# A change to a kernel

A Trainium2 kernel in raw Bass. Each change is traced through the code before it is run; then its result is given, and at the end why.

## The inputs

From the reference program:

~~~python
kernel_name = 'mk_xattn_ffn_d1_seqx_r8_34cb50'
~~~

The reference program's inputs, by name, type and shape:

~~~text
x: float32 [4, 256, 256]
ctx_1024: float32 [4, 256, 128]
L0_xattn_in_proj_w: float32 [256, 128]
L0_xattn_conv_w: float32 [256, 4]
L0_xattn_conv_b: float32 [256]
L0_xattn_x_proj_w: float32 [40, 256]
L0_xattn_dt_proj_w: float32 [256, 8]
L0_xattn_dt_proj_b: float32 [256]
L0_xattn_A_log: float32 [256, 16]
L0_xattn_D: float32 [256]
L0_ffn_gate_w: float32 [1024, 256]
L0_ffn_gate_b: float32 [1024]
L0_ffn_val_w: float32 [1024, 256]
L0_ffn_val_b: float32 [1024]
L0_ffn_out_w: float32 [256, 1024]
L0_ffn_out_b: float32 [256]
~~~

## The kernel

This version passes the check below. Parts that the changes do not touch are left out, as marked.

~~~python
from contextlib import ExitStack
import concourse.bass as bass
from concourse import mybir
F32 = mybir.dt.float32
BF16 = mybir.dt.bfloat16
I32 = mybir.dt.int32
ALU = mybir.AluOpType
ACT = mybir.ActivationFunctionType
AX = mybir.AxisListType
P = 128
B, L, DM, DI = 4, 256, 128, 256
G, BG = 2, 2
EH, LB = DI // P, L // P
NS, DR, TAPS = 16, 8, 4
GT = BG * LB
W = BG * L
HID = 4 * DI
HT = HID // P
BANK = 512
CH = HID // BANK
MAGIC = 12582912.0
RSQRT_SEED = float(0x5F3759DF)
EPS = 1e-5
FLOOR = 1e-5
QMAX = 127.0
NDR = 3
NST = 3
NWS = 4
UNITS = NS * EH
CROW = P
BIAS_AT = (20, 21, 25, 26, 30, 31)
SPLIT = 96
def work_tiles():
    order = ["ctx0", "conv0", "conv1", "xproj", "dtw", "xc00", "xc01", "proj0", "pre00", "pre01",
             "ctx1", "xc10", "xc11", "z0", "z1", "z2", "z3", "proj1", "pre10", "pre11", "wsum"]
    order += [f"w{m}{k}" for m in "gvo" for k in range(4)]
    for g in range(G):
        order += [f"acol{g}", f"q{g}0", f"q{g}1"]
        order += [f"gate{g}{t}{c}" for t in range(GT) for c in range(CH)]
        order += [f"val{g}{t}{c}" for t in range(GT) for c in range(CH)]
        for t in range(GT):
            order += [f"gt{g}{t}{k}" for k in range(CH)] + [f"out{g}{t}"]
    return {name: (i % 2, i // 2) for i, name in enumerate(order)}
def block_program(nc, x, ctx, in_proj_w, conv_w, conv_b, x_proj_w, dt_proj_w, dt_proj_b, A_log, D,
                  gate_w, gate_b, val_w, val_b, out_w, out_b, out):
    TILE = work_tiles()
    stack = ExitStack()
    with stack:
        def sb(name, shape, dt=F32):
            return stack.enter_context(nc.sbuf_tensor(name, shape, dt))
        def pb(name, shape, dt=F32):
            return stack.enter_context(nc.psum_tensor(name, shape, dt))
        def sem(name):
            return stack.enter_context(nc.semaphore(name))
        ident = sb("ident", [P, P])
        ones = sb("ones", [P, P])
        pick = sb("pick", [CROW, 2 * NS], BF16)
        sel = sb("sel", [CROW, 2 * NS, P], BF16)
        ctx_in = sb("ctx_in", [P, B * LB, DM])
        x_in = sb("x_in", [P, B * LB, DI])
        inproj = sb("inproj", [P, EH, DM])
        convw = sb("convw", [P, EH, TAPS])
        convb = sb("convb", [P, EH])
        xproj = sb("xproj", [DR + 2 * NS, DI])
        dtw = sb("dtw", [P, EH, DR])
# ... lines 66 to 76 left out
        wtapT = sb("wtapT", [P, TAPS, EH, P])
        ctxT = sb("ctxT", [P, G, BG, L + TAPS - 1])
# ... lines 79 to 81 left out
        proj = sb("proj", [CROW, W])
        split_hi = sb("split_hi", [CROW, W], BF16)
        split_mid = sb("split_mid", [CROW, W], BF16)
        cparts = sb("cparts", [CROW, G, W], BF16)
        bsb = sb("bsb", [P, 2, W])
        pre = sb("pre", [P, 2, W])
        mag = sb("mag", [P, 2, W])
        lnw = sb("lnw", [P, 2, W])
# ... lines 90 to 93 left out
        drive = sb("drive", [P, NDR, EH, W])
        state = sb("state", [P, NST, W])
# ... lines 96 to 99 left out
        xhat = sb("xhat", [P, B * LB, DI])
        szT = sb("szT", [P, G, GT, DI])
        wabs = sb("wabs", [P, 4])
        wgam = sb("wgam", [P, 4])
        wrec = sb("wrec", [P, 4])
        junk = xhat[:].rearrange("p t d -> p (t d)")
        gwT = sb("gwT", [P, 2, HID], BF16)
        vwT = sb("vwT", [P, 2, HID], BF16)
        owT = sb("owT", [P, HT, DI], BF16)
        grow = sb("grow", [SPLIT, HID], BF16)
        vrow = sb("vrow", [SPLIT, HID], BF16)
        bpart = wtapT[:].rearrange("p k h e -> p (k h e)").bitcast(BF16)[0:SPLIT].rearrange("p (m n) -> p m n", m=2)
# ... lines 112 to 117 left out
        acol = sb("acol", [SPLIT, W], BF16)
        qT = sb("qT", [P, 2, W], BF16)
        gv = wstage[:, 0:2].rearrange("p a b -> p (a b)").rearrange("p (t h) -> p t h", t=GT)
        gT = sb("gT", [P, 2, HT, P], BF16)
        fin = wtap[:].rearrange("p k h e -> p (k h e)").rearrange("p (t d) -> p t d", t=GT)
        work = [pb(f"work{i}", [P, BANK]) for i in range(2)]
        decay = [pb(f"decay{i}", [P, BANK]) for i in range(2)]
        bwide = pb("bwide", [P, BANK])
        cwide = pb("cwide", [P, BANK])
        ysum = pb("ysum", [P, GT, DI])
        s_first, s_small = sem("in_proj_and_taps_loaded"), sem("small_inputs_loaded")
        s_ctx = [sem(f"ctx_loaded{g}") for g in range(G)]
        s_x = [sem(f"x_loaded{g}") for g in range(G)]
        s_w, s_bias = sem("weights_loaded"), sem("biases_loaded")
        s_out = sem("out_stored")
        s_pool, s_dve, s_act = sem("pool_chain"), sem("dve_chain"), sem("act_chain")
        s_ident, s_const = sem("ident_ready"), sem("constants_ready")
        full = [sem(f"work_full{i}") for i in range(2)]
        read = [sem(f"work_read{i}") for i in range(2)]
        s_wtap = sem("wtap_ready")
        s_xhat = sem("xhat_ready")
        s_cparts = sem("cparts_ready")
# ... lines 140 to 142 left out
        s_decay = sem("decay_ready")
        s_forget = sem("first_decays_zero")
        s_sel = sem("selector_ready")
        s_bwide, s_bsb = sem("bwide_ready"), sem("bsb_ready")
        s_drive = sem("drive_ready")
        s_scan = sem("scan_done")
        s_cwide = sem("cwide_ready")
        s_wst = sem("wstate_ready")
# ... lines 151 to 159 left out
        def wait_full(eng, name):
            bank, k = TILE[name]
            eng.wait_ge(full[bank], k + 1)
            return work[bank]
        def release(ins, name):
            ins.then_inc(read[TILE[name][0]], 1)
        def wait_read(eng, name):
            bank, k = TILE[name]
            eng.wait_ge(read[bank], k + 1)
        @block.sync
        def _(sp):
# ... lines 171 to 180 left out
            row = lambda v, n: v.rearrange("(a n) -> a n", a=1).to_broadcast([n, v.shape[0]])
            sp.dma_start(gbias[:], row(gate_b, SPLIT)).then_inc(s_bias, 16)
            sp.dma_start(vbias[:], row(val_b, SPLIT)).then_inc(s_bias, 16)
            sp.dma_start(obias[:], row(out_b, P)).then_inc(s_bias, 16)
            out_v = out.rearrange("b (c p) d -> p (b c) d", p=P)
            for k in range(G * GT):
                sp.wait_ge(s_fin, k + 1)
                sp.dma_start(out_v[:, k], fin[:, k % GT]).then_inc(s_out, 16)
            sp.wait_ge(s_out, 16 * G * GT)
        @block.gpsimd
        def _(pool):
            done = [0]
            def link(ins):
                done[0] += 1
                ins.then_inc(s_pool, 1)
                pool.wait_ge(s_pool, done[0])
# ... lines 197 to 201 left out
            link(nc.gpsimd.memset(pick[:], 0.0))
            for j in range(1, 4):
                link(nc.gpsimd.affine_select(out=pick[:], in_=pick[:], compare_op=ALU.not_equal, fill=1.0,
                                             base=-32 * j, pattern=[[-1, 2 * NS]], channel_multiplier=1))
            nc.gpsimd.memset(ones[:], 1.0)
            nc.gpsimd.memset(apart[:], 0.0)
            nc.gpsimd.memset(cparts[:], 0.0).then_inc(s_const, 1)
            def skip_terms(g):
                for eh in range(EH):
# ... lines 211 to 215 left out
            def scan_drive(m):
                if m % NS == 0:
                    pool.wait_ge(s_du, EH * (m // NS + 1))
                pool.wait_ge(s_bsb, m + 1)
                if m >= NDR:
                    pool.wait_ge(s_scan, EH * (m - NDR + 1))
                nc.gpsimd.tensor_tensor(drive[:, m % NDR], du[:, m // NS],
                                        bsb[:, m % 2].unsqueeze(1).to_broadcast([P, EH, W]),
                                        ALU.mult).then_inc(s_drive, 1)
            def scale_biases():
                pool.wait_ge(s_bias, 48)
                pool.wait_ge(s_wrec, 1)
                for m, v in enumerate((gbias, vbias)):
                    nc.gpsimd.tensor_scalar(v[:], v[:], wrec[0:SPLIT, m:m + 1], 1.0,
                                            ALU.mult, ALU.mult).then_inc(s_bpool, 1)
            def bias_rest(k):
                for m, v in enumerate((gbias, vbias)):
                    pool.wait_ge(s_bact, 2 * k + m + 1)
                    nc.gpsimd.tensor_tensor(v[:], v[:], bpart[:, m], ALU.subtract).then_inc(s_bpool, 1)
            def residual(g):
                pool.wait_ge(s_x1, g + 1)
                if g:
                    pool.wait_ge(s_fin, GT * g)
                for t in range(GT):
                    last = nc.gpsimd.tensor_tensor(x1b[:, t], x1[:, t], obias[:], ALU.add)
                last.then_inc(s_x1b, 1)
            for g in range(G):
                for n in range(NS):
                    scan_drive(g * NS + n)
                    if g == 0 and n == 4:
                        skip_terms(1)
                    if g == 0 and n == 8:
                        scale_biases()
                    if g == 0 and n == 12:
                        bias_rest(0)
                    if g == 0 and n == 14:
                        bias_rest(1)
                    if g == 1 and n == 2:
                        residual(0)
            residual(1)
        @block.scalar
        def _(act):
            done = [0]
            def link(ins):
                done[0] += 1
                ins.then_inc(s_act, 1)
                act.wait_ge(s_act, done[0])
# ... lines 263 to 274 left out
                release(nc.scalar.activation(wtapT[:, 2 * k:2 * k + 2].rearrange("p k h e -> p (k h e)"), t[:],
                                             ACT.Copy), f"conv{k}")
            act.wait_ge(s_const, 1)
            nc.scalar.activation(sel[:], pick[:].unsqueeze(2).to_broadcast([CROW, 2 * NS, P]),
                                 ACT.Copy).then_inc(s_sel, 1)
            t = wait_full(act, "xproj")
            v = t[:, 0:EH * 64].rearrange("p (h k) -> p h k", h=EH)
            for j in range(1, 4):
# ... lines 283 to 286 left out
            def channels(g):
                for eh in range(EH):
                    t = wait_full(act, f"xc{g}{eh}")
                    release(nc.scalar.activation(u[:, g, eh], t[:], ACT.Silu, bias=convb[:, eh:eh + 1]), f"xc{g}{eh}")
            def projections(g):
                t = wait_full(act, f"proj{g}")
                if g:
                    act.wait_ge(s_cparts, g)
                release(nc.scalar.activation(proj[:], t[0:CROW, :], ACT.Copy), f"proj{g}")
            def pre_delta(g, eh):
                t = wait_full(act, f"pre{g}{eh}")
                if g:
                    act.wait_ge(s_du, EH * (g - 1) + eh + 1)
                nc.scalar.activation(mag[:, eh], t[:], ACT.Abs, bias=dtb[:, eh:eh + 1])
                release(nc.scalar.activation(pre[:, eh], t[:], ACT.Identity, bias=dtb[:, eh:eh + 1]), f"pre{g}{eh}")
            def exp_ln(g, eh):
                wait_read(act, f"pre{g}{eh}")
                link(nc.scalar.activation(mag[:, eh], mag[:, eh], ACT.Exp, scale=-1.0))
                nc.scalar.activation(lnw[:, eh], mag[:, eh], ACT.Ln, bias=1.0).then_inc(s_expln, 1)
            def spread_b(m):
                act.wait_ge(s_bwide, m + 1)
                if m >= 2:
                    act.wait_ge(s_drive, m - 1)
                nc.scalar.activation(bsb[:, m % 2], bwide[:], ACT.Copy).then_inc(s_bsb, 1)
            def gates(k):
                t = wait_full(act, f"z{k}")
                g, b = divmod(k, BG)
                release(nc.scalar.activation(szT[:, g, b * LB:(b + 1) * LB].rearrange("p c e -> p (c e)"), t[:],
                                             ACT.Silu), f"z{k}")
            def decays(i):
# ... lines 317 to 319 left out
                    act.wait_ge(s_du, EH * g + eh + 1)
                if i == 0:
                    act.wait_ge(s_forget, 1)
                if i >= 2:
                    act.wait_ge(s_scan, i - 1)
                v = decay[i % 2][:].rearrange("p (b l) -> p b l", b=BG)
                d = delta[:, g, eh].rearrange("p (b l) -> p b l", b=BG)
                nc.scalar.activation(v[:, :, 1:L], d[:, :, 1:L], ACT.Exp,
                                     scale=aneg[:, eh, n:n + 1]).then_inc(s_decay, 1)
            def weight_sum(m):
                if m == 0:
                    act.wait_ge(s_w, 48)
                else:
                    act.wait_ge(s_wabs, m)
                nc.scalar.activation(junk, (gw, vw, ow)[m].rearrange("p a b -> p (a b)"), ACT.Abs,
                                     accum_out=wabs[:, m:m + 1]).then_inc(s_wabs, 1)
            def weight_round(m):
                act.wait_ge(s_wrec, 1)
                v = (gw, vw, ow)[m].rearrange("p a b -> p (a b)")
                nc.scalar.activation(v, v, ACT.Copy, bias=MAGIC, scale=wrec[:, m:m + 1]).then_inc(s_wmag, 1)
# ... lines 340 to 364 left out
            def ffn_silu(g, t, c):
                name = f"gate{g}{t}{c}"
                bank = wait_full(act, name)
                if t == 0 and c == 0:
                    act.wait_ge(s_deq, g + 1)
                release(nc.scalar.activation(gv[:, t, c * BANK:(c + 1) * BANK], bank[:], ACT.Silu,
                                             scale=gam[:, 2, t:t + 1]), name)
            def ffn_hidden(g, step):
                t, k = divmod(step, 3)
                if k == CH:
                    return
                name = f"gt{g}{t}{k}"
                bank = wait_full(act, name)
                release(nc.scalar.activation(gT[:, t % 2, 4 * k:4 * k + 4].rearrange("p h t -> p (h t)"), bank[:],
                                             ACT.Copy, bias=-MAGIC), name)
            act.wait_ge(s_small, 16 * 6)
            channels(0)
            projections(0)
# ... lines 383 to 386 left out
            link(nc.scalar.activation(aneg[:], aneg[:], ACT.Copy, scale=-1.0))
            exp_ln(0, 0)
            exp_ln(0, 1)
            spread_b(0)
            spread_b(1)
            for j in range(UNITS):
                decays(j)
                if j == 1:
                    channels(1)
                    for k in range(B):
                        gates(k)
                    spread_b(2)
                if j % EH == 0 and j:
                    spread_b(j // EH + 2)
                if j == 6:
                    projections(1)
                if j == 8:
                    pre_delta(1, 0)
                if j == 9:
                    exp_ln(1, 0)
                if j == 10:
                    pre_delta(1, 1)
                if j == 11:
                    exp_ln(1, 1)
                if j in (4, 5, 7):
                    weight_sum(min(j - 4, 2))
                if j in (15, 16, 17):
                    weight_round(j - 15)
                if 20 <= j < 32:
                    weight_rows((j - 20) // 4, (j - 20) % 4)
                if j in BIAS_AT:
                    bias_part(*divmod(BIAS_AT.index(j), 2))
            for j in range(UNITS):
                decays(UNITS + j)
                if j % EH == 0 and UNITS + j < 2 * UNITS - 2 * EH:
                    spread_b((UNITS + j) // EH + 2)
                if j == 2:
                    ffn_columns(0)
                if j == 6:
                    for k in range(GT * CH):
                        ffn_silu(0, k // CH, k % CH)
                if 17 <= j < 29:
                    ffn_hidden(0, j - 17)
            ffn_columns(1)
            for k in range(GT * CH):
                ffn_silu(1, k // CH, k % CH)
            for k in range(12):
                ffn_hidden(1, k)
        @block.vector
        def _(dve):
            done = [0]
            def link(ins):
                done[0] += 1
                ins.then_inc(s_dve, 1)
                dve.wait_ge(s_dve, done[0])
# ... lines 442 to 473 left out
            def context(g):
                t = wait_full(dve, f"ctx{g}")
                release(nc.vector.tensor_copy(ctxT[:, g, :, TAPS - 1:],
                                              t[:].rearrange("p (b l) -> p b l", b=BG)), f"ctx{g}")
# ... lines 478 to 499 left out
            def scan(i):
                dve.wait_ge(s_decay, i + 1)
                dve.wait_ge(s_drive, i // EH + 1)
                if i >= NST:
                    dve.wait_ge(s_wst, i - NST + 1)
                nc.vector.tensor_tensor_scan(state[:, i % NST], decay[i % 2][:], drive[:, i // EH % NDR, i % EH], 0.0,
                                             ALU.mult, ALU.add).then_inc(s_scan, 1)
            def weigh(i):
                dve.wait_ge(s_scan, i + 1)
                dve.wait_ge(s_cwide, i // EH + 1)
                if i >= NWS:
                    dve.wait_ge(s_ysum, i - NWS + 1)
                nc.vector.tensor_tensor(wstate[:, i % NWS], state[:, i % NST], cwide[:],
                                        ALU.mult).then_inc(s_wst, 1)
# ... lines 514 to 527 left out
            def weight_scales():
                t = wait_full(dve, "wsum")
                release(nc.vector.tensor_scalar(wgam[:, 0:3], t[:, 0:3], 1.0 / (DI * HID), FLOOR, ALU.mult, ALU.max),
                        "wsum")
                wait_read(dve, "wsum")
                nc.vector.reciprocal(wrec[:, 0:3], wgam[:, 0:3]).then_inc(s_wrec, 1)
            def clip_weights(m):
                dve.wait_ge(s_wmag, m + 1)
                v = wstage[:, m]
                nc.vector.tensor_scalar(v, v, MAGIC + 1.0, MAGIC - 1.0, ALU.min, ALU.max).then_inc(s_wclip, 1)
# ... lines 538 to 563 left out
            def ffn_value(g, t, c):
                name = f"val{g}{t}{c}"
                bank = wait_full(dve, name)
                wait_read(dve, f"gate{g}{t}{c}")
                v = gv[:, t, c * BANK:(c + 1) * BANK]
                release(nc.vector.scalar_tensor_tensor(v, bank[:], gam[:, 3, t:t + 1], v, ALU.mult, ALU.mult), name)
# ... lines 570 to 590 left out
            deltas(0, 0)
            deltas(0, 1)
            context(1)
            for j in range(UNITS):
                scan(j)
                if j:
                    weigh(j - 1)
                if j == 8:
                    split_c(1)
                if j in (11, 13):
                    deltas(1, (j - 11) // 2)
                if j == 12:
                    weight_scales()
                if j in (17, 19, 21):
                    clip_weights((j - 17) // 2)
            weigh(UNITS - 1)
            for j in range(UNITS):
                scan(UNITS + j)
                if j:
                    weigh(UNITS + j - 1)
                if j == 0:
                    gate_and_add(0)
                    ffn_input(0)
                if 9 <= j < 17:
                    t, c = divmod(j - 9, CH)
                    ffn_value(0, t, c)
                    if c == CH - 1:
                        ffn_quantise(0, t)
                if j >= 20 and j % 3 == 2:
                    ffn_output(0, (j - 20) // 3)
            weigh(2 * UNITS - 1)
            gate_and_add(1)
            ffn_input(1)
            for t in range(GT):
                for c in range(CH):
                    ffn_value(1, t, c)
                ffn_quantise(1, t)
            for t in range(GT):
                ffn_output(1, t)
        @block.tensor
        def _(pe):
            def work_tile(name):
                bank, k = TILE[name]
                if k:
                    pe.wait_ge(read[bank], k)
                return work[bank]
            def fill(ins, name):
                ins.then_inc(full[TILE[name][0]], 1)
            def turn(dst, src, **flags):
                return nc.tensor.matmul(dst, lhsT=src, rhs=ident[0:src.shape[0], 0:src.shape[0]], start=True,
                                        stop=True, is_transpose=True, **flags)
            def context(g):
                name = f"ctx{g}"
                t = work_tile(name)
                pe.wait_ge(s_ctx[g], 16)
                for k in range(GT):
                    last = turn(t[:, k * P:(k + 1) * P], ctx_in[:, g * GT + k])
                fill(last, name)
# ... lines 649 to 661 left out
            t = work_tile("xproj")
# ... lines 663 to 665 left out
            t = work_tile("dtw")
# ... lines 667 to 669 left out
            def convolve(g):
                if g == 0:
                    pe.wait_ge(s_const, 1)
                    wait_read(pe, "conv1")
                wait_read(pe, f"ctx{g}")
                for eh in range(EH):
                    name = f"xc{g}{eh}"
                    t = work_tile(name)
                    for k in range(TAPS):
                        last = nc.tensor.matmul(t[:], lhsT=wtapT[:, k, eh], rhs=ctxT[:, g, :, k:k + L],
                                                start=k == 0, stop=k == TAPS - 1)
                    fill(last, name)
            def project(g):
                name = f"proj{g}"
# ... lines 684 to 707 left out
            def add_to_y(src, g, eh, start):
                for k in range(GT):
                    last = nc.tensor.matmul(ysum[:, k, eh * P:(eh + 1) * P], lhsT=src[:, k * P:(k + 1) * P],
                                            rhs=ident[:], start=start and k % LB == 0, stop=True,
                                            is_transpose=True, skip_group_check=True)
                return last
            def skips(g):
                if g:
                    pe.wait_ge(s_gated, g)
                for eh in range(EH):
                    pe.wait_ge(s_skip, EH * g + eh + 1)
                    add_to_y(skip[:, g, eh], g, eh, eh == 0)
            def spread_b(m):
                if m % NS == 0:
                    pe.wait_ge(s_cparts, m // NS + 1)
                if m == 0:
                    pe.wait_ge(s_sel, 1)
                if m:
                    pe.wait_ge(s_bsb, m)
                nc.tensor.matmul(bwide[:], lhsT=sel[:, m % NS], rhs=cparts[:, m // NS], start=True,
                                 stop=True).then_inc(s_bwide, 1)
            def spread_c(m):
                if m:
                    pe.wait_ge(s_wst, EH * m)
                nc.tensor.matmul(cwide[:], lhsT=sel[:, NS + m % NS], rhs=cparts[:, m // NS], start=True,
                                 stop=True).then_inc(s_cwide, 1)
            def sum_step(i):
                g, j = divmod(i, UNITS)
                pe.wait_ge(s_wst, i + 1)
                add_to_y(wstate[:, i % NWS], g, j % EH, False).then_inc(s_ysum, 1)
            def scan_step(i):
                m = i // EH
                if i % EH == 0 and m + 2 < G * NS:
                    spread_b(m + 2)
                if i % EH == 0 and m:
                    spread_c(m)
                if i == UNITS + 1:
                    skips(1)
                if i:
                    sum_step(i - 1)
            def weight_sum():
                t = work_tile("wsum")
                pe.wait_ge(s_wabs, 3)
                fill(nc.tensor.matmul(t[:, 0:3], lhsT=ones[:], rhs=wabs[:, 0:3], start=True, stop=True), "wsum")
            def weight_rows(m, k):
# ... lines 753 to 799 left out
            def ffn_output(g, t):
                name = f"out{g}{t}"
                bank = work_tile(name)
                wait_read(pe, f"gt{g}{t}{CH - 1}")
                for h in range(HT):
                    last = nc.tensor.matmul(bank[:, 0:DI], lhsT=gT[:, t % 2, h], rhs=owT[:, h], start=h == 0,
                                            stop=h == HT - 1)
                fill(last, name)
            def ffn_step(g, j):
                if j == 2:
                    ffn_columns(g)
                if j == 5:
                    ffn_product(g, 0, 0, "gate")
                    ffn_product(g, 0, 1, "gate")
                if j == 6:
                    for k in range(2, GT * CH):
                        ffn_product(g, k // CH, k % CH, "gate")
                if 8 <= j < 16:
                    ffn_product(g, (j - 8) // CH, j % CH, "val")
                if 16 <= j < 28:
                    t, k = divmod(j - 16, 3)
                    if k < 2:
                        ffn_hidden(g, t, k)
                    else:
                        ffn_output(g, t)
            convolve(0)
            project(0)
            pre_delta(0, 0)
            pre_delta(0, 1)
            context(1)
            spread_b(0)
            spread_c(0)
            spread_b(1)
            convolve(1)
            for k in range(B):
                gates(k)
            skips(0)
            for j in range(UNITS):
                scan_step(j)
                if j == 4:
                    project(1)
                if j in (6, 7):
                    pre_delta(1, j - 6)
                if j == 9:
                    weight_sum()
                if 19 <= j < 31:
                    weight_rows((j - 19) // 4, (j - 19) % 4)
            for j in range(UNITS):
                scan_step(UNITS + j)
                ffn_step(0, j)
            sum_step(2 * UNITS - 1)
            for j in range(2, UNITS):
                ffn_step(1, j)
_INS = ["x", "ctx_1024", "L0_xattn_in_proj_w", "L0_xattn_conv_w", "L0_xattn_conv_b", "L0_xattn_x_proj_w",
        "L0_xattn_dt_proj_w", "L0_xattn_dt_proj_b", "L0_xattn_A_log", "L0_xattn_D", "L0_ffn_gate_w",
        "L0_ffn_gate_b", "L0_ffn_val_w", "L0_ffn_val_b", "L0_ffn_out_w", "L0_ffn_out_b"]
def kernel(**inputs):
# ... lines 857 to 861 left out
    for name in _INS:
        a = np.ascontiguousarray(inputs[name])
        arrays[f"in_{name}"] = a
        args.append(nc.dram_tensor(f"in_{name}", a.shape, mybir.dt.from_np(a.dtype), kind="ExternalInput").ap())
    args.append(nc.dram_tensor("out_0", (B, L, DI), F32, kind="ExternalOutput").ap())
# ... lines 867 to 870 left out
~~~

## The check

Each version is built for the chip and then run in the instruction-level simulator with its race detector on. The run must end, and the outputs must be finite and agree with the reference within bounds. A version can fail by a data race, a semaphore race, a deadlock, NaN or inf, wrong values, a read of memory that it has not written, or a refusal by the build. The simulator fills memory that was never written with NaN and refuses most reads of bytes that still belong to an earlier tile. The race detector takes semaphore waits and drains, with what follows from them, as order. Queue order serves between TensorE's matmuls and transposes, except in the row-tile case below; on another engine it does not order a compute instruction's write after an earlier compute instruction's read, whatever the distance. It also counts as data races, when nothing orders them, two engines on one PSUM bank and 32-partition quadrant, reads included; two matmuls from different row tiles of one tiling mode into one bank and quadrant; and two Pool instructions in which different Q7 cores both read or both write the same 16 partitions, the cores being counted from each operand's start partition. A wait on an engine's compute instruction covers its earlier compute instructions. Most reads of SBUF or PSUM bytes last written under another tensor's name are refused, padding included.

## Change 1, to the kernel above

~~~diff
--- before.py
+++ after.py
@@ -24,23 +24,44 @@
 FLOOR = 1e-5
 QMAX = 127.0
 NDR = 3
+ND = 3
+NB = 2
+NBB = 3
+PERIOD = 7
 NST = 3
 NWS = 4
 UNITS = NS * EH
 CROW = P
-BIAS_AT = (20, 21, 25, 26, 30, 31)
+ACT_WSUM = (3, 5, 7)
+ACT_ROUND = (18, 22, 24)
+ACT_BIAS = (21, 23, 29, 31, 33, 35)
+POOL_BIAS = (13, 17)
+DVE_CLIP = (20, 24, 27)
+PE_ROWS = (26, 27, 28, 29, 31, 33)
+ACT_ROWS = (28, 29, 30, 31, 34, 36)
+PE_GATES, ACT_GATES = (17, 23), (20, 26)
+FFN0 = 38
 SPLIT = 96
 def work_tiles():
-    order = ["ctx0", "conv0", "conv1", "xproj", "dtw", "xc00", "xc01", "proj0", "pre00", "pre01",
-             "ctx1", "xc10", "xc11", "z0", "z1", "z2", "z3", "proj1", "pre10", "pre11", "wsum"]
-    order += [f"w{m}{k}" for m in "gvo" for k in range(4)]
+    first = ["ctx0", "conv0", "conv1", "xproj", "dtw", "xc00", "xc01", "proj0", "pre00", "pre01", "ctx1"]
+    scans = [f"xc1{eh}" for eh in range(EH)] + ["proj1", "wsum", "pre10", "pre11", "z0", "z1", "z2", "z3"]
+    scans += [f"w{m}{k}" for m in "gvo" for k in range(4)]
+    last = []
     for g in range(G):
-        order += [f"acol{g}", f"q{g}0", f"q{g}1"]
-        order += [f"gate{g}{t}{c}" for t in range(GT) for c in range(CH)]
-        order += [f"val{g}{t}{c}" for t in range(GT) for c in range(CH)]
-        for t in range(GT):
-            order += [f"gt{g}{t}{k}" for k in range(CH)] + [f"out{g}{t}"]
-    return {name: (i % 2, i // 2) for i, name in enumerate(order)}
+        part = [f"acol{g}", f"q{g}0", f"q{g}1"]
+        for t in range(GT + g):
+            if t < GT:
+                part += [f"gate{g}{t}{c}" for c in range(CH)] + [f"val{g}{t}{c}" for c in range(CH)]
+            if t >= g:
+                part += [f"gt{g}{t - g}{k}" for k in range(CH)] + [f"out{g}{t - g}"]
+        scans, last = (scans + part, last) if g == 0 else (scans, part)
+    tiles, used = {}, [0] * 8
+    for names, banks in ((first, (0, 1, 2, 3)), (scans, (0, 1)), (last, (0, 1, 4, 5, 6, 7))):
+        for i, name in enumerate(names):
+            bank = banks[i % len(banks)]
+            tiles[name] = (bank, used[bank])
+            used[bank] += 1
+    return tiles
 def block_program(nc, x, ctx, in_proj_w, conv_w, conv_b, x_proj_w, dt_proj_w, dt_proj_b, A_log, D,
                   gate_w, gate_b, val_w, val_b, out_w, out_b, out):
     TILE = work_tiles()
@@ -54,8 +75,8 @@
             return stack.enter_context(nc.semaphore(name))
         ident = sb("ident", [P, P])
         ones = sb("ones", [P, P])
-        pick = sb("pick", [CROW, 2 * NS], BF16)
-        sel = sb("sel", [CROW, 2 * NS, P], BF16)
+        pick = sb("pick", [CROW, NS], BF16)
+        sel = sb("sel", [CROW, NS, P], BF16)
         ctx_in = sb("ctx_in", [P, B * LB, DM])
         x_in = sb("x_in", [P, B * LB, DI])
         inproj = sb("inproj", [P, EH, DM])
@@ -83,7 +104,7 @@
         split_hi = sb("split_hi", [CROW, W], BF16)
         split_mid = sb("split_mid", [CROW, W], BF16)
         cparts = sb("cparts", [CROW, G, W], BF16)
-        bsb = sb("bsb", [P, 2, W])
+        ball = sb("ball", [P, NBB, NB, W])
         pre = sb("pre", [P, 2, W])
         mag = sb("mag", [P, 2, W])
         lnw = sb("lnw", [P, 2, W])
@@ -102,10 +123,11 @@
         wabs = sb("wabs", [P, 4])
         wgam = sb("wgam", [P, 4])
         wrec = sb("wrec", [P, 4])
-        junk = xhat[:].rearrange("p t d -> p (t d)")
-        gwT = sb("gwT", [P, 2, HID], BF16)
-        vwT = sb("vwT", [P, 2, HID], BF16)
-        owT = sb("owT", [P, HT, DI], BF16)
+        ternary = sb("ternary", [P, 3, HT * DI], BF16)
+        gwT = ternary[:, 0].rearrange("p (d n) -> p d n", d=2)
+        vwT = ternary[:, 1].rearrange("p (d n) -> p d n", d=2)
+        owT = ternary[:, 2].rearrange("p (h d) -> p h d", h=HT)
+        junk = ternary[:].rearrange("p m n -> p (m n)").bitcast(F32)[:, 0:HT * DI]
         grow = sb("grow", [SPLIT, HID], BF16)
         vrow = sb("vrow", [SPLIT, HID], BF16)
         bpart = wtapT[:].rearrange("p k h e -> p (k h e)").bitcast(BF16)[0:SPLIT].rearrange("p (m n) -> p m n", m=2)
@@ -121,10 +143,13 @@
         gT = sb("gT", [P, 2, HT, P], BF16)
         fin = wtap[:].rearrange("p k h e -> p (k h e)").rearrange("p (t d) -> p t d", t=GT)
         work = [pb(f"work{i}", [P, BANK]) for i in range(2)]
-        decay = [pb(f"decay{i}", [P, BANK]) for i in range(2)]
-        bwide = pb("bwide", [P, BANK])
+        decay = [pb(f"decay{i}", [P, BANK]) for i in range(ND)]
         cwide = pb("cwide", [P, BANK])
         ysum = pb("ysum", [P, GT, DI])
+        yflat = ysum[:].rearrange("p t e -> p (t e)")
+        banks = [work[0][:], work[1][:], yflat[:, 0:BANK], yflat[:, BANK:2 * BANK],
+                 decay[0][:], decay[1][:], decay[2][:], cwide[:]]
+        b_rows = nc.dram_tensor("b_rows", (G * NS, W), F32, kind="Internal").ap()
         s_first, s_small = sem("in_proj_and_taps_loaded"), sem("small_inputs_loaded")
         s_ctx = [sem(f"ctx_loaded{g}") for g in range(G)]
         s_x = [sem(f"x_loaded{g}") for g in range(G)]
@@ -132,8 +157,8 @@
         s_out = sem("out_stored")
         s_pool, s_dve, s_act = sem("pool_chain"), sem("dve_chain"), sem("act_chain")
         s_ident, s_const = sem("ident_ready"), sem("constants_ready")
-        full = [sem(f"work_full{i}") for i in range(2)]
-        read = [sem(f"work_read{i}") for i in range(2)]
+        full = [sem(f"bank_full{i}") for i in range(8)]
+        read = [sem(f"bank_read{i}") for i in range(8)]
         s_wtap = sem("wtap_ready")
         s_xhat = sem("xhat_ready")
         s_cparts = sem("cparts_ready")
@@ -143,7 +168,8 @@
         s_decay = sem("decay_ready")
         s_forget = sem("first_decays_zero")
         s_sel = sem("selector_ready")
-        s_bwide, s_bsb = sem("bwide_ready"), sem("bsb_ready")
+        s_bstored = sem("b_rows_stored")
+        s_ball = [sem(f"b_loaded{i}") for i in range(NBB)]
         s_drive = sem("drive_ready")
         s_scan = sem("scan_done")
         s_cwide = sem("cwide_ready")
@@ -160,7 +186,7 @@
         def wait_full(eng, name):
             bank, k = TILE[name]
             eng.wait_ge(full[bank], k + 1)
-            return work[bank]
+            return banks[bank]
         def release(ins, name):
             ins.then_inc(read[TILE[name][0]], 1)
         def wait_read(eng, name):
@@ -182,6 +208,15 @@
             sp.dma_start(gbias[:], row(gate_b, SPLIT)).then_inc(s_bias, 16)
             sp.dma_start(vbias[:], row(val_b, SPLIT)).then_inc(s_bias, 16)
             sp.dma_start(obias[:], row(out_b, P)).then_inc(s_bias, 16)
+            for g in range(G):
+                wait_read(sp, f"proj{g}")
+                sp.dma_start(b_rows[g * NS:(g + 1) * NS], proj[32:32 + NS]).then_inc(s_bstored, 16)
+                sp.wait_ge(s_bstored, 16 * (g + 1))
+                for c in range(g * NS // NB, (g + 1) * NS // NB):
+                    if c >= NBB:
+                        sp.wait_ge(s_drive, NB * (c - NBB + 1))
+                    rows = b_rows[c * NB:(c + 1) * NB].rearrange("(a n) w -> a n w", a=1).to_broadcast([P, NB, W])
+                    sp.dma_start(ball[:, c % NBB], rows).then_inc(s_ball[c % NBB], 16)
             out_v = out.rearrange("b (c p) d -> p (b c) d", p=P)
             for k in range(G * GT):
                 sp.wait_ge(s_fin, k + 1)
@@ -202,7 +237,7 @@
             link(nc.gpsimd.memset(pick[:], 0.0))
             for j in range(1, 4):
                 link(nc.gpsimd.affine_select(out=pick[:], in_=pick[:], compare_op=ALU.not_equal, fill=1.0,
-                                             base=-32 * j, pattern=[[-1, 2 * NS]], channel_multiplier=1))
+                                             base=-32 * j - NS, pattern=[[-1, NS]], channel_multiplier=1))
             nc.gpsimd.memset(ones[:], 1.0)
             nc.gpsimd.memset(apart[:], 0.0)
             nc.gpsimd.memset(cparts[:], 0.0).then_inc(s_const, 1)
@@ -216,11 +251,12 @@
             def scan_drive(m):
                 if m % NS == 0:
                     pool.wait_ge(s_du, EH * (m // NS + 1))
-                pool.wait_ge(s_bsb, m + 1)
+                c = m // NB
+                pool.wait_ge(s_ball[c % NBB], 16 * (c // NBB + 1))
                 if m >= NDR:
                     pool.wait_ge(s_scan, EH * (m - NDR + 1))
                 nc.gpsimd.tensor_tensor(drive[:, m % NDR], du[:, m // NS],
-                                        bsb[:, m % 2].unsqueeze(1).to_broadcast([P, EH, W]),
+                                        ball[:, c % NBB, m % NB].unsqueeze(1).to_broadcast([P, EH, W]),
                                         ALU.mult).then_inc(s_drive, 1)
             def scale_biases():
                 pool.wait_ge(s_bias, 48)
@@ -242,14 +278,12 @@
             for g in range(G):
                 for n in range(NS):
                     scan_drive(g * NS + n)
-                    if g == 0 and n == 4:
+                    if g == 0 and n == 9:
                         skip_terms(1)
                     if g == 0 and n == 8:
                         scale_biases()
-                    if g == 0 and n == 12:
-                        bias_rest(0)
-                    if g == 0 and n == 14:
-                        bias_rest(1)
+                    if g * NS + n in POOL_BIAS:
+                        bias_rest(POOL_BIAS.index(g * NS + n))
                     if g == 1 and n == 2:
                         residual(0)
             residual(1)
@@ -275,7 +309,7 @@
                 release(nc.scalar.activation(wtapT[:, 2 * k:2 * k + 2].rearrange("p k h e -> p (k h e)"), t[:],
                                              ACT.Copy), f"conv{k}")
             act.wait_ge(s_const, 1)
-            nc.scalar.activation(sel[:], pick[:].unsqueeze(2).to_broadcast([CROW, 2 * NS, P]),
+            nc.scalar.activation(sel[:], pick[:].unsqueeze(2).to_broadcast([CROW, NS, P]),
                                  ACT.Copy).then_inc(s_sel, 1)
             t = wait_full(act, "xproj")
             v = t[:, 0:EH * 64].rearrange("p (h k) -> p h k", h=EH)
@@ -292,6 +326,7 @@
                 t = wait_full(act, f"proj{g}")
                 if g:
                     act.wait_ge(s_cparts, g)
+                    act.wait_ge(s_bstored, 16 * g)
                 release(nc.scalar.activation(proj[:], t[0:CROW, :], ACT.Copy), f"proj{g}")
             def pre_delta(g, eh):
                 t = wait_full(act, f"pre{g}{eh}")
@@ -303,11 +338,6 @@
                 wait_read(act, f"pre{g}{eh}")
                 link(nc.scalar.activation(mag[:, eh], mag[:, eh], ACT.Exp, scale=-1.0))
                 nc.scalar.activation(lnw[:, eh], mag[:, eh], ACT.Ln, bias=1.0).then_inc(s_expln, 1)
-            def spread_b(m):
-                act.wait_ge(s_bwide, m + 1)
-                if m >= 2:
-                    act.wait_ge(s_drive, m - 1)
-                nc.scalar.activation(bsb[:, m % 2], bwide[:], ACT.Copy).then_inc(s_bsb, 1)
             def gates(k):
                 t = wait_full(act, f"z{k}")
                 g, b = divmod(k, BG)
@@ -320,9 +350,9 @@
                     act.wait_ge(s_du, EH * g + eh + 1)
                 if i == 0:
                     act.wait_ge(s_forget, 1)
-                if i >= 2:
-                    act.wait_ge(s_scan, i - 1)
-                v = decay[i % 2][:].rearrange("p (b l) -> p b l", b=BG)
+                if i >= ND:
+                    act.wait_ge(s_scan, i - ND + 1)
+                v = decay[i % ND][:].rearrange("p (b l) -> p b l", b=BG)
                 d = delta[:, g, eh].rearrange("p (b l) -> p b l", b=BG)
                 nc.scalar.activation(v[:, :, 1:L], d[:, :, 1:L], ACT.Exp,
                                      scale=aneg[:, eh, n:n + 1]).then_inc(s_decay, 1)
@@ -369,14 +399,12 @@
                     act.wait_ge(s_deq, g + 1)
                 release(nc.scalar.activation(gv[:, t, c * BANK:(c + 1) * BANK], bank[:], ACT.Silu,
                                              scale=gam[:, 2, t:t + 1]), name)
-            def ffn_hidden(g, step):
-                t, k = divmod(step, 3)
-                if k == CH:
-                    return
-                name = f"gt{g}{t}{k}"
-                bank = wait_full(act, name)
-                release(nc.scalar.activation(gT[:, t % 2, 4 * k:4 * k + 4].rearrange("p h t -> p (h t)"), bank[:],
-                                             ACT.Copy, bias=-MAGIC), name)
+            def ffn_hidden(g, t):
+                for k in range(CH):
+                    name = f"gt{g}{t}{k}"
+                    bank = wait_full(act, name)
+                    release(nc.scalar.activation(gT[:, t % 2, 4 * k:4 * k + 4].rearrange("p h t -> p (h t)"), bank[:],
+                                                 ACT.Copy, bias=-MAGIC), name)
             act.wait_ge(s_small, 16 * 6)
             channels(0)
             projections(0)
@@ -387,51 +415,45 @@
             link(nc.scalar.activation(aneg[:], aneg[:], ACT.Copy, scale=-1.0))
             exp_ln(0, 0)
             exp_ln(0, 1)
-            spread_b(0)
-            spread_b(1)
-            for j in range(UNITS):
-                decays(j)
-                if j == 1:
+            for i in range(G * UNITS):
+                decays(i)
+                if i in ACT_WSUM:
+                    weight_sum(ACT_WSUM.index(i))
+                if i == 10:
                     channels(1)
-                    for k in range(B):
-                        gates(k)
-                    spread_b(2)
-                if j % EH == 0 and j:
-                    spread_b(j // EH + 2)
-                if j == 6:
+                if i == 13:
                     projections(1)
-                if j == 8:
-                    pre_delta(1, 0)
-                if j == 9:
-                    exp_ln(1, 0)
-                if j == 10:
-                    pre_delta(1, 1)
-                if j == 11:
-                    exp_ln(1, 1)
-                if j in (4, 5, 7):
-                    weight_sum(min(j - 4, 2))
-                if j in (15, 16, 17):
-                    weight_round(j - 15)
-                if 20 <= j < 32:
-                    weight_rows((j - 20) // 4, (j - 20) % 4)
-                if j in BIAS_AT:
-                    bias_part(*divmod(BIAS_AT.index(j), 2))
-            for j in range(UNITS):
-                decays(UNITS + j)
-                if j % EH == 0 and UNITS + j < 2 * UNITS - 2 * EH:
-                    spread_b((UNITS + j) // EH + 2)
-                if j == 2:
+                if i in (15, 16):
+                    pre_delta(1, i - 15)
+                if i in (16, 17):
+                    exp_ln(1, i - 16)
+                if i in ACT_ROUND:
+                    weight_round(ACT_ROUND.index(i))
+                if i in ACT_GATES:
+                    for k in range(2):
+                        gates(2 * ACT_GATES.index(i) + k)
+                if i in ACT_ROWS:
+                    for k in range(2):
+                        weight_rows(*divmod(2 * ACT_ROWS.index(i) + k, 4))
+                if i in ACT_BIAS:
+                    bias_part(*divmod(ACT_BIAS.index(i), 2))
+                if i == FFN0 + 2:
                     ffn_columns(0)
-                if j == 6:
-                    for k in range(GT * CH):
-                        ffn_silu(0, k // CH, k % CH)
-                if 17 <= j < 29:
-                    ffn_hidden(0, j - 17)
+                t, k = divmod(i - FFN0 - 3, PERIOD)
+                if t >= 0 and k == 0:
+                    for c in range(CH):
+                        ffn_silu(0, t, c)
+                t, k = divmod(i - FFN0 - 9, PERIOD)
+                if t >= 0 and k == 0:
+                    ffn_hidden(0, t)
+            ffn_hidden(0, GT - 1)
             ffn_columns(1)
-            for k in range(GT * CH):
-                ffn_silu(1, k // CH, k % CH)
-            for k in range(12):
-                ffn_hidden(1, k)
+            for t in range(GT + 1):
+                if t < GT:
+                    for c in range(CH):
+                        ffn_silu(1, t, c)
+                if t:
+                    ffn_hidden(1, t - 1)
         @block.vector
         def _(dve):
             done = [0]
@@ -502,7 +524,7 @@
                 dve.wait_ge(s_drive, i // EH + 1)
                 if i >= NST:
                     dve.wait_ge(s_wst, i - NST + 1)
-                nc.vector.tensor_tensor_scan(state[:, i % NST], decay[i % 2][:], drive[:, i // EH % NDR, i % EH], 0.0,
+                nc.vector.tensor_tensor_scan(state[:, i % NST], decay[i % ND][:], drive[:, i // EH % NDR, i % EH], 0.0,
                                              ALU.mult, ALU.add).then_inc(s_scan, 1)
             def weigh(i):
                 dve.wait_ge(s_scan, i + 1)
@@ -591,49 +613,47 @@
             deltas(0, 0)
             deltas(0, 1)
             context(1)
-            for j in range(UNITS):
-                scan(j)
-                if j:
-                    weigh(j - 1)
-                if j == 8:
+            for i in range(G * UNITS):
+                scan(i)
+                if i:
+                    weigh(i - 1)
+                if i == 13:
+                    weight_scales()
+                if i == 16:
                     split_c(1)
-                if j in (11, 13):
-                    deltas(1, (j - 11) // 2)
-                if j == 12:
-                    weight_scales()
-                if j in (17, 19, 21):
-                    clip_weights((j - 17) // 2)
-            weigh(UNITS - 1)
-            for j in range(UNITS):
-                scan(UNITS + j)
-                if j:
-                    weigh(UNITS + j - 1)
-                if j == 0:
+                if i in (18, 20):
+                    deltas(1, (i - 18) // 2)
+                if i in DVE_CLIP:
+                    clip_weights(DVE_CLIP.index(i))
+                if i == UNITS + 1:
                     gate_and_add(0)
+                if i == UNITS + 3:
                     ffn_input(0)
-                if 9 <= j < 17:
-                    t, c = divmod(j - 9, CH)
-                    ffn_value(0, t, c)
-                    if c == CH - 1:
-                        ffn_quantise(0, t)
-                if j >= 20 and j % 3 == 2:
-                    ffn_output(0, (j - 20) // 3)
+                t, k = divmod(i - FFN0 - 1, PERIOD)
+                if t >= 0 and k in (4, 5):
+                    ffn_value(0, t, k - 4)
+                if t >= 0 and k == 5:
+                    ffn_quantise(0, t)
+                if t > 0 and k == 1:
+                    ffn_output(0, t - 1)
             weigh(2 * UNITS - 1)
             gate_and_add(1)
+            ffn_output(0, GT - 1)
             ffn_input(1)
-            for t in range(GT):
-                for c in range(CH):
-                    ffn_value(1, t, c)
-                ffn_quantise(1, t)
-            for t in range(GT):
-                ffn_output(1, t)
+            for t in range(GT + 1):
+                if t < GT:
+                    for c in range(CH):
+                        ffn_value(1, t, c)
+                    ffn_quantise(1, t)
+                if t:
+                    ffn_output(1, t - 1)
         @block.tensor
         def _(pe):
             def work_tile(name):
                 bank, k = TILE[name]
                 if k:
                     pe.wait_ge(read[bank], k)
-                return work[bank]
+                return banks[bank]
             def fill(ins, name):
                 ins.then_inc(full[TILE[name][0]], 1)
             def turn(dst, src, **flags):
@@ -673,11 +693,16 @@
                     wait_read(pe, "conv1")
                 wait_read(pe, f"ctx{g}")
                 for eh in range(EH):
-                    name = f"xc{g}{eh}"
-                    t = work_tile(name)
                     for k in range(TAPS):
-                        last = nc.tensor.matmul(t[:], lhsT=wtapT[:, k, eh], rhs=ctxT[:, g, :, k:k + L],
-                                                start=k == 0, stop=k == TAPS - 1)
+                        convolve_tap(g, eh, k)
+            def convolve_tap(g, eh, k):
+                name = f"xc{g}{eh}"
+                t = banks[TILE[name][0]]
+                if k == 0:
+                    work_tile(name)
+                last = nc.tensor.matmul(t[:], lhsT=wtapT[:, k, eh], rhs=ctxT[:, g, :, k:k + L],
+                                        start=k == 0, stop=k == TAPS - 1)
+                if k == TAPS - 1:
                     fill(last, name)
             def project(g):
                 name = f"proj{g}"
@@ -717,19 +742,14 @@
                 for eh in range(EH):
                     pe.wait_ge(s_skip, EH * g + eh + 1)
                     add_to_y(skip[:, g, eh], g, eh, eh == 0)
-            def spread_b(m):
+            def spread_c(m):
                 if m % NS == 0:
                     pe.wait_ge(s_cparts, m // NS + 1)
                 if m == 0:
                     pe.wait_ge(s_sel, 1)
-                if m:
-                    pe.wait_ge(s_bsb, m)
-                nc.tensor.matmul(bwide[:], lhsT=sel[:, m % NS], rhs=cparts[:, m // NS], start=True,
-                                 stop=True).then_inc(s_bwide, 1)
-            def spread_c(m):
-                if m:
+                else:
                     pe.wait_ge(s_wst, EH * m)
-                nc.tensor.matmul(cwide[:], lhsT=sel[:, NS + m % NS], rhs=cparts[:, m // NS], start=True,
+                nc.tensor.matmul(cwide[:], lhsT=sel[:, m % NS], rhs=cparts[:, m // NS], start=True,
                                  stop=True).then_inc(s_cwide, 1)
             def sum_step(i):
                 g, j = divmod(i, UNITS)
@@ -737,14 +757,12 @@
                 add_to_y(wstate[:, i % NWS], g, j % EH, False).then_inc(s_ysum, 1)
             def scan_step(i):
                 m = i // EH
-                if i % EH == 0 and m + 2 < G * NS:
-                    spread_b(m + 2)
                 if i % EH == 0 and m:
                     spread_c(m)
-                if i == UNITS + 1:
+                if i == UNITS + 2:
                     skips(1)
-                if i:
-                    sum_step(i - 1)
+                if i > 1:
+                    sum_step(i - 2)
             def weight_sum():
                 t = work_tile("wsum")
                 pe.wait_ge(s_wabs, 3)
@@ -805,51 +823,61 @@
                     last = nc.tensor.matmul(bank[:, 0:DI], lhsT=gT[:, t % 2, h], rhs=owT[:, h], start=h == 0,
                                             stop=h == HT - 1)
                 fill(last, name)
-            def ffn_step(g, j):
-                if j == 2:
-                    ffn_columns(g)
-                if j == 5:
-                    ffn_product(g, 0, 0, "gate")
-                    ffn_product(g, 0, 1, "gate")
-                if j == 6:
-                    for k in range(2, GT * CH):
-                        ffn_product(g, k // CH, k % CH, "gate")
-                if 8 <= j < 16:
-                    ffn_product(g, (j - 8) // CH, j % CH, "val")
-                if 16 <= j < 28:
-                    t, k = divmod(j - 16, 3)
-                    if k < 2:
-                        ffn_hidden(g, t, k)
-                    else:
-                        ffn_output(g, t)
+            def ffn_products(g, t, kind):
+                for c in range(CH):
+                    ffn_product(g, t, c, kind)
+            def ffn_turn(g, t):
+                for k in range(CH):
+                    ffn_hidden(g, t, k)
             convolve(0)
             project(0)
             pre_delta(0, 0)
             pre_delta(0, 1)
             context(1)
-            spread_b(0)
             spread_c(0)
-            spread_b(1)
-            convolve(1)
-            for k in range(B):
-                gates(k)
+            for name in ("proj0", "ctx1"):
+                wait_read(pe, name)
             skips(0)
-            for j in range(UNITS):
-                scan_step(j)
-                if j == 4:
+            for i in range(G * UNITS):
+                scan_step(i)
+                if i < EH * TAPS:
+                    convolve_tap(1, *divmod(i, TAPS))
+                if i == 11:
                     project(1)
-                if j in (6, 7):
-                    pre_delta(1, j - 6)
-                if j == 9:
+                if i == 12:
                     weight_sum()
-                if 19 <= j < 31:
-                    weight_rows((j - 19) // 4, (j - 19) % 4)
-            for j in range(UNITS):
-                scan_step(UNITS + j)
-                ffn_step(0, j)
+                if i in (13, 14):
+                    pre_delta(1, i - 13)
+                if i in PE_GATES:
+                    for k in range(2):
+                        gates(2 * PE_GATES.index(i) + k)
+                if i in PE_ROWS:
+                    for k in range(2):
+                        weight_rows(*divmod(2 * PE_ROWS.index(i) + k, 4))
+                if i == FFN0:
+                    ffn_columns(0)
+                t, k = divmod(i - FFN0 - 1, PERIOD)
+                if t > 0 and k == 0:
+                    ffn_output(0, t - 1)
+                if t >= 0 and k == 0:
+                    ffn_products(0, t, "gate")
+                if t >= 0 and k == 3:
+                    ffn_products(0, t, "val")
+                if t >= 0 and k == 6:
+                    ffn_turn(0, t)
+            sum_step(2 * UNITS - 2)
             sum_step(2 * UNITS - 1)
-            for j in range(2, UNITS):
-                ffn_step(1, j)
+            ffn_turn(0, GT - 1)
+            ffn_output(0, GT - 1)
+            pe.wait_ge(s_wst, 2 * UNITS)
+            ffn_columns(1)
+            for t in range(GT + 1):
+                if t < GT:
+                    ffn_products(1, t, "gate")
+                    ffn_products(1, t, "val")
+                if t:
+                    ffn_turn(1, t - 1)
+                    ffn_output(1, t - 1)
 _INS = ["x", "ctx_1024", "L0_xattn_in_proj_w", "L0_xattn_conv_w", "L0_xattn_conv_b", "L0_xattn_x_proj_w",
         "L0_xattn_dt_proj_w", "L0_xattn_dt_proj_b", "L0_xattn_A_log", "L0_xattn_D", "L0_ffn_gate_w",
         "L0_ffn_gate_b", "L0_ffn_val_w", "L0_ffn_val_b", "L0_ffn_out_w", "L0_ffn_out_b"]
~~~

### Trace

1. The diff, hunk by hunk.
- Constants: ND=3, NB=2, NBB=3, PERIOD=7, FFN0=38, and slot tuples for weight and gate work.
- `work_tiles`: tiles over eight PSUM banks in groups `first`, `scans`, `last`.
- `pick`, `sel`: NS columns. `bsb` becomes `ball`; `ternary` holds gwT, vwT, owT and `junk`.
- PSUM: three decay banks, no `bwide`, list `banks`, DRAM `b_rows`.
- Semaphores: eight `full`/`read`; `s_bstored` and `s_ball` replace the bwide/bsb pair.
- SP: stores B rows, then broadcasts them into `ball`.
- Pool: `pick` base, drive operand, positions of the skip and bias work.
- ACT, DVE, PE: loops over i in 0..63 with the FFN at period 7, tails after them, `convolve_tap`, and `sum_step` two units late.

2. PSUM space and bank aliases. work 2, decay 3, cwide 1, and ysum 4*256*4 = 4096 bytes = 2 banks, so 8 in all. `banks[2]` and `banks[3]` are views of ysum itself, so the tensor name stays the same. Does `skips(0)` overwrite a tile still being read there? proj0 is (3,1) and ctx1 is (2,2). `wait_read(pe, name)` asks read[3]>=2 and read[2]>=3 before `skips(0)`. Closed. Banks 4..7 first serve as work tiles for g=1 with k=0 and no wait in `work_tile`, but `pe.wait_ge(s_wst, 2 * UNITS)` means all 64 weighs, and the scans before them, have finished. Closed.

3. The decay ring. `decays(i)` waits s_scan >= i-2, so scan(i-3) has left slot i%3. For i=3 that is 1, for i=40 it is 38, for i=63 it is 61. The lines that zero the first columns are left out; whether they cover decay[2] is not visible.

4. B through DRAM. The new `pick` sets p = 32j+16+n, rows 48..63, 80..95 and 112..127, which are the C rows of each copy; B is proj[32:48]. SP stores after `wait_read(sp, "proj0")` and waits s_bstored 16 before loading. The Trainium skill on DMA says that only the full increment means the data has landed; that is what is waited for. Chunk 3 reuses slot 0 after s_drive>=2, chunk 7 after 10, chunk 15 after 26; each is the count of drives that used the slot's former chunk. Pool waits 16*(c//3+1) on a semaphore per slot. ACT's `projections(1)` waits s_bstored 16 before it overwrites `proj`. Closed.

5. `junk` is 2048 fp32 of the 3072 in `ternary`, and `weight_sum` writes it at i=3,5,7. The later ternary rows depend on wrec, and wsum waits s_wabs>=3 before wrec can come. The bodies of `weight_rows` are left out, but `weight_round` at 18 waits s_wrec on ACT, ahead of ACT's row work at 28. Closed.

6. SBUF growth: ball 12288 minus bsb 4096, less 4096 from sel and 32 from pick, is about +4 KiB. The total cannot be formed from the printed lines.

7. Tile order on PE for the scans. xc10 (i=0..3), xc11 (4..7), proj1 (11), wsum (12), pre10 and pre11 (13,14), z (17,23), rows (26..33), acol0 and q (38) follow the list. Gates at 39+7t, vals at 42+7t, turns at 45+7t and outputs at 46+7t also match the list.

8. Does the boundary between groups lock up? DVE's `gate_and_add(0)` at i=33 can need at most sum_step(31), which PE issues at i=33. That step needs s_wst>=32, from DVE i=32. PE's `skips(1)` at i=34 follows `spread_c(17)`, which needs s_wst>=34, from DVE i=34 after the gating. No cycle in the printed waits.

9. The first trip of the FFN, t=0. PE 39 fills the gates; ACT 41 reads them; PE 42 fills the vals; DVE 43 and 44 read them; PE 45 turns; ACT 47 copies; PE 46 outputs after that copy. DVE 47 reads out00, which frees the bank for gate011. ACT reaches 47 with scan>=45, which DVE 44 supplies. This trip works.

10. The last trip, t=3. The loops end at i=63.
- PE: gates at 60, vals at 63; turn and output are in the tail (`ffn_turn(0, GT - 1)`).
- ACT: silu at 41+21=62; `ffn_hidden(0, GT - 1)` in the tail.
- DVE: `divmod(i - FFN0 - 1, PERIOD)` at i=63 is divmod(24, 7) = (3, 3). `if t >= 0 and k in (4, 5)` needs i=64 and 65.
Does the DVE tail supply the missing pair? It runs `weigh(2 * UNITS - 1)`, `gate_and_add(1)`, `ffn_output(0, GT - 1)`, `ffn_input(1)`, and then values for g=1 only. `ffn_value(0,3,0)`, `ffn_value(0,3,1)` and `ffn_quantise(0,3)` are issued nowhere. The removed loop had them at j=15,16.

11. The consequence in semaphores. Part 0 begins at index 22 of `scans`, so gate030 is index 46, bank 0, k = 3+23 = 26. val030 is (0,27), val031 is (1,27), gt030 is (0,28), out03 is (0,29). To fill gt030, through the same `work_tile` claim, PE must pass read[0]>=28. Releases on bank 0 stop at 27, with gate030, since val030 is released only by `ffn_value`. The body of PE's `ffn_hidden` is partly left out, but even if it did not claim the tile, `wait_full` and `wait_read` count on these positions: the read[0] count stays one short, and `wait_read(pe, "gt031")` in `ffn_output` would face the same shortfall on bank 1.

12. Can anything still move? DVE waits in `ffn_output(0,3)` for out03, which PE has not filled. ACT waits in `ffn_hidden(0,3)` for gt030. Pool's `residual(1)` waits s_fin>=4, which needs that output. SP waits s_fin. No engine can add the missing release, on any schedule.

13. Weighing. The missing value and quantise work of token tile 3 in group 0 is certain on every schedule and stalls PE, ACT, DVE, Pool and SP after the last scan. The doubts left are decay[2]'s first columns and the SBUF total, both in unseen lines and less likely. The ring, DRAM and alias changes close. The forecast is a hang at the end of group 0's FFN.

Verdict before the run: it deadlocks (chance of passing: 3 in 100).

### Result

The version deadlocked.

~~~text
DeadlockException: Deadlock detected!
simulate(): machine quiescent with 14 timeline(s) still parked — deadlock:
  Core 0: PE waits for ACT, ACT waits for PE.
  Core 0: PE is stuck at I-2317 (EventSemaphore, just before kernel.py:660): bank_read0 (Sem122) is 27 and must be >= 28. ACT I-567 (Activation, kernel.py:406) would add 1, but ACT is stuck at it; 7 more instructions would add to it.
  Core 0: ACT is stuck at I-567 (Activation, kernel.py:406): bank_full0 (Sem114) is 28 and must be >= 29. PE I-2321 (Matmult, kernel.py:660) would add 1
~~~

## Trying a fix

Steps 10 and 11 found this fault. PE's `bank_read0` 27 against 28 is the claim of gt030 at (0,28), short of val030's release; ACT's `bank_full0` 28 against 29 awaits gt030's fill. The DVE tail must issue tile 3's values and quantise before `ffn_input(1)`.

~~~diff
--- before.py
+++ after.py
@@ -638,4 +638,7 @@
                     ffn_output(0, t - 1)
             weigh(2 * UNITS - 1)
+            for c in range(CH):
+                ffn_value(0, GT - 1, c)
+            ffn_quantise(0, GT - 1)
             gate_and_add(1)
             ffn_output(0, GT - 1)
~~~

PE fills val030 and val031 at i=63 without needing later DVE work, so both values can run; their releases bring bank_read0 and bank_read1 to 28, and tile 3 can turn. Placing them before `gate_and_add(1)` keeps the original order. Group 1's bank claims also close on paper. No space is added. The remaining risk is a fault hidden by the hang, such as decay[2]'s unseen first columns or a race, so passing is likely but not sure. Chance of passing: 76 in 100.

The patched version passed the check.

The run confirms that the three added statements let every engine finish with values in bounds; the patched version was not run on a chip. It cures the fault by issuing the missing work, and the wait counts of the change stay as they were. It gives up no part of the change. The run tested only the place before `gate_and_add(1)`; the printed code shows no other missing stage.

## Why change 1 failed

The deciding rule is in the code: `pe.wait_ge(read[bank], k)` needs a release of every earlier tile of the bank. In the first kernel `if 9 <= j < 17:` reached all eight values of group 0 inside the loop, so no tail had to add any of them. A chip would hang too (not run): the semaphore wait is unsatisfiable.

The trace in hindsight. The forecast of the trace was right, by the true cause. Step 10 decided it, and step 11's positions and counts hold.

Step 4 has one false phrase: "each is the count of drives that used the slot's former chunk". Each chunk feeds 2 drives; 10 and 26 count all drives up to the end of the former chunk. The closure stands.

Step 11 left PE's claim in `ffn_hidden` open, since the body is left out; the message confirms it. Step 3 (decay[2]'s first columns) and step 6 (SBUF total) rested on unseen lines; the patched version passes with the same lines, which settles both for the checker only.

To carry over. When a software pipeline with a period is spread over a fixed loop, compute each engine's last trip for the last tile, and check that each stage falling beyond the loop is issued in that engine's tail, because a single missing release stops every later tile of the bank.
